# A change to a kernel

A Trainium2 kernel in raw Bass. Each change is traced through the code before it is run; then its result is given, and at the end why.

## The inputs

From the reference program:

~~~python
kernel_name = 'mk_rec_standalone_d1_rec_r8_3d0e9f'
_drawn_inputs = setup_inputs
def setup_inputs(seed: int=0):
    np.random.seed(seed)
    _w = jnp.asarray
    def _rec_inputs():
        import jax
        import jax.numpy as jnp
        _rk = jax.random.key(seed)
        r_inputs = -0.000520686 + 1.00062 * jax.random.normal(jax.random.fold_in(_rk, 1), (512, 256), jnp.float32)
        return r_inputs
    r_inputs = _rec_inputs()
    def _L0_rec_setup():
        import jax, jax.numpy as jnp
        import numpy as np
        NUM_FIELDS = 32
        EMBED_DIM = 64
        CIN_UNITS = [128, 128, 128]
        BATCH = 1024
        key = jax.random.key(seed)
        ks = jax.random.split(key, 9)
        inputs = jax.random.normal(ks[0], (BATCH, NUM_FIELDS * EMBED_DIM), dtype=jnp.float32)
        W1 = jax.random.normal(ks[1], (CIN_UNITS[0], NUM_FIELDS * NUM_FIELDS), dtype=jnp.float32) * 0.02
        b1 = jax.random.normal(ks[2], (CIN_UNITS[0],), dtype=jnp.float32) * 0.02
        W2 = jax.random.normal(ks[3], (CIN_UNITS[1], NUM_FIELDS * CIN_UNITS[0]), dtype=jnp.float32) * 0.02
        b2 = jax.random.normal(ks[4], (CIN_UNITS[1],), dtype=jnp.float32) * 0.02
        W3 = jax.random.normal(ks[5], (CIN_UNITS[2], NUM_FIELDS * CIN_UNITS[1]), dtype=jnp.float32) * 0.02
        b3 = jax.random.normal(ks[6], (CIN_UNITS[2],), dtype=jnp.float32) * 0.02
        fc_W = jax.random.normal(ks[7], (1, sum(CIN_UNITS)), dtype=jnp.float32) * 0.02
        fc_b = jax.random.normal(ks[8], (1,), dtype=jnp.float32) * 0.02
        return {'inputs': inputs, 'W1': W1, 'b1': b1, 'W2': W2, 'b2': b2, 'W3': W3, 'b3': b3, 'fc_W': fc_W, 'fc_b': fc_b}
    _L0_rec_all = _L0_rec_setup()
    _L0_rec_in = {k: v for k, v in _L0_rec_all.items() if k in ('W1', 'b1', 'W2', 'b2', 'W3', 'b3', 'fc_W', 'fc_b')}
    del _L0_rec_all
    return {'r_inputs': r_inputs, 'L0_rec_W1': _L0_rec_in['W1'], 'L0_rec_b1': _L0_rec_in['b1'], 'L0_rec_W2': _L0_rec_in['W2'], 'L0_rec_b2': _L0_rec_in['b2'], 'L0_rec_W3': _L0_rec_in['W3'], 'L0_rec_b3': _L0_rec_in['b3'], 'L0_rec_fc_W': _L0_rec_in['fc_W'], 'L0_rec_fc_b': _L0_rec_in['fc_b']}
def setup_inputs(seed=0):
    import zlib
    import numpy as np
    out = dict(_drawn_inputs(seed))
    spreads = {}
    factors = {}
    for name, (base, spread) in spreads.items():
        noise = np.random.default_rng([zlib.crc32(name.encode()), seed]).standard_normal(out[name].shape)
        drawn = base * np.exp(spread * noise) if base else spread * noise
        out[name] = jnp.asarray(drawn.astype(out[name].dtype))
    for name, factor in factors.items():
        out[name] = (out[name] * factor).astype(out[name].dtype)
    return out
~~~

## The kernel

This version passes the check below. Lines that stand in the diff are not repeated here, as marked.

~~~python
from contextlib import ExitStack
import concourse.bass as bass
from concourse import mybir
P = 128
B = 64
H = 32
D = 64
M = 128
COLS = B * D
N = 512
CHUNKS = COLS // N
J = 4
TILES = 4
HALF = H // 2
HALVES = 2
PER_HALF = TILES // HALVES
PAIRED = 4
EVEN, LIN = TILES, TILES + 2
W_PARTS, A_PARTS = TILES + 2, TILES + 3
TERM_HI, TERM_LO, TERM_HI2, TERMS = 0, 32, 64, 96
# ... lines 21 to 29 stand in the diff
    f32r = mybir.dt.float32r
# ... lines 31 to 39 stand in the diff
            return ctx.enter_context(nc.sbuf_tensor(name, shape, dt))
        def pb(name, shape):
            return ctx.enter_context(nc.psum_tensor(name, shape, f32))
        def sem(name):
            return ctx.enter_context(nc.semaphore(name))
        early = ExitStack()
        def early_sb(name, shape, dt=f32):
            return early.enter_context(nc.sbuf_tensor(name, shape, dt))
        per_chunk = 2 * TILES * N
        early_sb("features_of_chunks_0_to_3", [P, 4 * per_chunk])
        w3_sb = early_sb("w3_sb", [P, H, M])
        w2_sb = early_sb("w2_sb", [P, H * M])
        w1_sb = early_sb("w1_sb", [P, 2, W_PARTS, M])
# ... lines 53 to 65 stand in the diff
        xs = sb("xs", [P, CHUNKS, N], f32r)
        zz = sb("zz", [TERMS, PAIRED, N], f32r)
        x_in = sb("x_in", [P, X_BUFS, N])
        r_in = sb("r_in", [P, 2, TILES, N])
        w1_hi = sb("w1_hi", [P, W_PARTS, M], f32r)
# ... lines 71 to 77 stand in the diff
        vt_sb = sb("vt_sb", [P, M])
        v_st = sb("v_st", [P, V_COLS])
# ... lines 80 to 86 stand in the diff
        total = sb("total", [P, 2, B])
        y_sb = sb("y_sb", [1, B])
        fcb_sb = sb("fcb_sb", [1, 1])
        z_ps = pb("z_ps", [P, TILES, N])
        x1_ps = [pb("x1_ps0", [P, N]), pb("x1_ps1", [P, N])]
        a_ps = [pb("a_ps0", [P, N]), pb("a_ps1", [P, N])]
        vt_ps = a_ps[0][:, 0:M]
        v_ps = a_ps[1][:, 0:P]
        q_ps = a_ps[1][:, N - 1:N]
        y_ps = x1_ps[0][0:1, 0:B]
        x_here = [sem(f"x_here{i}") for i in range(X_BUFS)]
        r_here = [sem(f"r_here{i}") for i in range(2)]
        vec_in, w1_in, x16_in, xp_in = sem("vec_in"), sem("w1_in"), sem("x16_in"), sem("xp_in")
        w3_in = [sem(f"w3_in{i}") for i in range(4)]
        w2_in = [sem(f"w2_in{i}") for i in range(ROUNDS)]
# ... lines 102 to 112 stand in the diff
        vt_ready, vt_saved, v_ready, v_saved = sem("vt_ready"), sem("vt_saved"), sem("v_ready"), sem("v_saved")
        q_ready, q_saved, a_ready, a_saved = sem("q_ready"), sem("q_saved"), sem("a_ready"), sem("a_saved")
# ... lines 115 to 121 stand in the diff
            return HALVES * c + half + 1
        def features_free(engine, c):
            if c == 4:
                engine.wait_ge(vt_ready, 1)
            if c == 5:
                engine.wait_ge(a_ready, ROUNDS)
            if c == 6:
                engine.wait_ge(a_lo_done, 2)
# ... lines 130 to 136 stand in the diff
            def load_x(c):
                if c >= X_BUFS:
                    sp.wait_ge(z_done, count(c - X_BUFS, 1))
                    sp.wait_ge(xs_lo, c - X_BUFS + 1)
                sp.dma_start(x_in[:, c % X_BUFS, :], xl[:, c * N:(c + 1) * N]).then_inc(x_here[c % X_BUFS], 16)
# ... lines 142 to 215 stand in the diff
                    pool.wait_ge(acc_done, c - 1)
                nc.gpsimd.tensor_tensor(x1[:, 0, :], x1[:, 0, :], x1[:, c, :], ALU.add).then_inc(acc_done, 1)
# ... lines 218 to 261 stand in the diff
                    pool.wait_ge(xsum_done, steps)
                dst = xp[:, 0:left, :] if left > 1 else xsum[:, :].rearrange("p (n b) -> p n b", n=1)
# ... lines 264 to 273 stand in the diff
        def _(act):
            def copy(dst, src):
                return nc.scalar.activation(dst, src, ACT.Copy)
            def split_x(c):
                act.wait_ge(x_here[c % X_BUFS], 16 * (c // X_BUFS + 1))
                copy(xs[:, c, :], x_in[:, c % X_BUFS, :]).then_inc(xs_hi, 1)
            def hi(c, half):
# ... lines 281 to 339 stand in the diff
            hi(3, 1)
            split_x(4)
            save_x1(2)
# ... lines 343 to 390 stand in the diff
            def product(c):
                dve.wait_ge(x1_saved, c + 1)
# ... lines 393 to 428 stand in the diff
            nc.vector.tensor_reduce(total[:, 0, :], x1[:, 0, :].rearrange("p (d b) -> p b d", b=B),
                                    axis=AX.X, op=ALU.add).then_inc(total_done, 1)
            product(CHUNKS - 1)
            dve.wait_ge(prod_done, CHUNKS)
# ... lines 433 to 488 stand in the diff
                    pe.wait_ge(w3_in[i // 2], 16)
                for g in range(4):
                    last = nc.tensor.matmul(vt_ps[32 * g:32 * g + 32, :], window[:, H - 1 - i:2 * H - 1 - i],
                                            w3_sb[:, 8 * g + i, :], start=(i == 0), stop=(i == 7))
            last.then_inc(vt_ready, 1)
            x1_half(1, 0)
            pe.wait_ge(ident_done, 2)
            pe.wait_ge(vt_saved, 1)
# ... lines 497 to 508 stand in the diff
                    first = HALF * M * g + N * t
                    last = nc.tensor.matmul(a_ps[t % 2][64 * g:64 * g + 64, :], v_st[:, :],
                                            w2_sb[:, first:first + N], start=True, stop=True)
# ... lines 512 to 530 stand in the diff
            for i in range(2):
                fc = bass.AP(vec[:, :].tensor, 4 + i, [list(vec[:, :].ap[0]), [0, B]])
                nc.tensor.matmul(y_ps, b23[:, i:i + 1], fc, start=(i == 0), stop=False)
            nc.tensor.matmul(y_ps, q_sb[:, :], xsum[:, :], start=False, stop=False)
            a_product(CHUNKS - 1)
            pe.wait_ge(ones_done, 1)
            for i in range(2):
                pe.wait_ge(total_done, i + 1)
                last = nc.tensor.matmul(y_ps, ones[:, :], total[:, i, :], start=False, stop=(i == 1))
            last.then_inc(y_ready, 1)
def fields():
    left = [[h for j in range(J) for h in range(H)] for k in range(TILES)]
    right = [[(h + J * k + j) % H for j in range(J) for h in range(H)] for k in range(TILES)]
    for e in range(2):
        rows = [p // 2 % HALF if p < TERMS and p % 2 == e else None for p in range(P)]
        left.append(rows)
        right.append([None if h is None else h + HALF for h in rows])
    return left, right
def kernel(**inputs):
    import numpy as np
    import concourse.bacc as bacc
    from concourse import mybir as _mybir
    from concourse.bass_utils import run_bass_kernel_spmd
    x = np.ascontiguousarray(np.asarray(inputs["r_inputs"]).reshape(B, H, D).transpose(1, 2, 0).reshape(H, COLS))
    left, right = fields()
    w1_in = np.asarray(inputs["L0_rec_W1"]).reshape(M, H, H)
    w1 = np.zeros((P, 2, W_PARTS, M), np.float32)
    for k in range(W_PARTS):
# ... lines 559 to 565 stand in the diff
        "x": x,
        "xl": np.ascontiguousarray(x[left[0]]),
        "xr": np.ascontiguousarray(x[np.array(right[:TILES])].reshape(TILES, P, CHUNKS, N).transpose(2, 1, 0, 3)),
        "w1": w1,
        "w2": np.ascontiguousarray(inputs["L0_rec_W2"]),
        "w3": np.ascontiguousarray(inputs["L0_rec_W3"]),
        "vecs": np.ascontiguousarray(np.stack([np.asarray(v) for v in vectors], axis=1)),
        "fc_b": np.ascontiguousarray(np.asarray(inputs["L0_rec_fc_b"]).reshape(1, 1)),
    }
    nc = bacc.Bacc("TRN2", target_bir_lowering=False, num_devices=1)
    args = [nc.dram_tensor(n, a.shape, _mybir.dt.from_np(a.dtype), kind="ExternalInput").ap()
            for n, a in arrays.items()]
    args.append(nc.dram_tensor("y", (1, B), _mybir.dt.float32, kind="ExternalOutput").ap())
    cin_kernel(nc, *args)
    r = run_bass_kernel_spmd(nc, [arrays], core_ids=[0])
    return r.results[0]["y"].reshape(B, 1)
~~~

## The check

Each version is built for the chip and then run in the instruction-level simulator with its race detector on. The run must end, and the outputs must be finite and agree with the reference within bounds. A version can fail by a data race, a semaphore race, a deadlock, NaN or inf, wrong values, a read of memory that it has not written, or a refusal by the build. The simulator fills memory that was never written with NaN and refuses most reads of bytes that still belong to an earlier tile.

## Change 1, to the kernel above

~~~diff
--- before.py
+++ after.py
@@ -21,9 +21,8 @@
 PICKED = 4
 X_BUFS = 3
 ROUNDS = 4
-SHIFT0 = H - 1
-SHIFTS = SHIFT0 + H + HALF
-FC2_COL = H + HALF
+EXT = H + HALF
+FC2_COL = EXT - 1
 V_COLS = 64
 def cin_kernel(nc, x, xl, xr, w1, w2, w3, vecs, fc_b, out):
     f32 = mybir.dt.float32
@@ -31,9 +30,7 @@
     ALU = mybir.AluOpType
     ACT = mybir.ActivationFunctionType
     AX = mybir.AxisListType
-    by_l = nc.dram_tensor("a_by_left", (SHIFTS * H, M), f32, kind="Internal").ap()
-    by_r = nc.dram_tensor("a_by_right", ((H + HALF) * H, M), f32, kind="Internal").ap()
-    by_fc2 = nc.dram_tensor("w2_by_fc2", (H, M), f32, kind="Internal").ap()
+    scratch = nc.dram_tensor("a_by_fields", (EXT * EXT, M), f32, kind="Internal").ap()
     ctx = ExitStack()
     with ctx:
         def sb(name, shape, dt=f32):
@@ -53,13 +50,12 @@
         f1 = early_sb("f1", [P, A_PARTS, M])
         f2 = early_sb("f2", [P, W_PARTS, M])
         early_sb("rest_of_chunk_6", [P, per_chunk - (3 * W_PARTS + A_PARTS) * M])
-        xa16 = early_sb("xa16", [P, N])
-        xb16 = early_sb("xb16", [P, N])
+        x16 = early_sb("x16", [P, 2, N])
         z16_hi = early_sb("z16_hi", [P, N], f32r)
         z16_lo = early_sb("z16_lo", [P, N], f32r)
         at_sb = early_sb("at_sb", [P, ROUNDS, N])
-        early_sb("x1_of_chunks_0_to_5", [P, 6 * N])
-        xp = early_sb("xp", [P, D // 4, B])
+        early_sb("x1_of_chunks_0_to_2", [P, 3 * N])
+        z_b = early_sb("z_b", [P, 2, PER_HALF, N])
         early.close()
         feat = sb("feat", [P, CHUNKS, 2, TILES, N], f32r)
         x1 = sb("x1", [P, CHUNKS, N])
@@ -71,7 +67,7 @@
         w1_lo = sb("w1_lo", [P, TILES, M], f32r)
         a_hi = sb("a_hi", [P, A_PARTS, M], f32r)
         a_lo = sb("a_lo", [P, TILES, M], f32r)
-        pick32 = sb("pick32", [P, H + HALF])
+        pick32 = sb("pick32", [P, EXT])
         pick = sb("pick", [P, TILES, P], f32r)
         ident = sb("ident", [P, P])
         window = sb("window", [P, 2 * H - 1])
@@ -80,7 +76,6 @@
         v_rep = sb("v_rep", [P, H, 4])
         vec = sb("vec", [P, 6])
         b23 = sb("b23", [P, 2])
-        once = sb("once", [P, 1])
         q_sb = sb("q_sb", [P, 1])
         ones = sb("ones", [P, 1])
         xsum = sb("xsum", [P, B])
@@ -102,11 +97,12 @@
         zz_in, out_done = sem("zz_in"), sem("out_done")
         a_out, f_main_in, f_rest_in = sem("a_out"), sem("f_main_in"), sem("f_rest_in")
         xs_hi, xs_lo, picked = sem("xs_hi"), sem("xs_lo"), sem("picked")
-        z_done, hi_done, lo_done = sem("z_done"), sem("hi_done"), sem("lo_done")
+        z_done, hi_done = sem("z_done"), sem("hi_done")
+        lo_done = [sem("lo_done_a"), sem("lo_done_b")]
         z16_done, hi16_done, lo16_done, xsum_done = sem("z16_done"), sem("hi16_done"), sem("lo16_done"), sem("xsum_done")
         pick32_done, pick_done = sem("pick32_done"), sem("pick_done")
         ident_done, ones_done, window_done = sem("ident_done"), sem("ones_done"), sem("window_done")
-        zeros_done, once_done = sem("zeros_done"), sem("once_done")
+        zeros_done, fcb_in = sem("zeros_done"), sem("fcb_in")
         fc2_done, b23_done = sem("fc2_done"), sem("b23_done")
         w_sum, w_hi_done, w_lo_done = sem("w_sum"), sem("w_hi_done"), sem("w_lo_done")
         f_sum, a_hi_done, a_lo_done = sem("f_sum"), sem("a_hi_done"), sem("a_lo_done")
@@ -115,7 +111,7 @@
         x1_ready, x1_saved = sem("x1_ready"), sem("x1_saved")
         b_ready, prod_done, acc_done = sem("b_ready"), sem("prod_done"), sem("acc_done")
         total_done, y_ready, y_done = sem("total_done"), sem("y_ready"), sem("y_done")
-        A_OUT = 16 * 7
+        ZEROS, A_OUT, F_MAIN, F_REST = 4, 16 * 3, 16 * 2 * J, 16 * 5
         def of_half(half):
             return slice(half * PER_HALF, (half + 1) * PER_HALF)
         def count(c, half):
@@ -130,7 +126,12 @@
                 engine.wait_ge(w_lo_done, 2)
             if c == 7:
                 engine.wait_ge(zz_in, 48)
+                engine.wait_ge(xsum_done, 4)
                 engine.wait_ge(a_out, A_OUT)
+        def z_of(c, half):
+            if half == 0:
+                return z_ps[:, of_half(0), :]
+            return z_b[:, c % 2, :, :] if c < PICKED else r_in[:, c % 2, of_half(1), :]
         block = ctx.enter_context(nc.Block())
         @block.sync
         def _(sp):
@@ -142,74 +143,75 @@
             def load_right(c):
                 if c >= PICKED + 2:
                     sp.wait_ge(z_done, count(c - 2, 1))
+                    sp.wait_ge(hi_done, count(c - 2, 1))
+                    sp.wait_ge(lo_done[1], c - 1)
                 sp.dma_start(r_in[:, c % 2, :, :], xr[c]).then_inc(r_here[c % 2], 16)
+            def load_w3(i):
+                part = slice(i * 2 * M, (i + 1) * 2 * M)
+                sp.dma_start(w3_sb[:, :, :].rearrange("q (g i) o -> q g (i o)", g=4)[:, :, part],
+                             w3.rearrange("q (g io) -> q g io", g=4)[:, :, part]).then_inc(w3_in[i], 16)
+            def load_w2(t):
+                part = slice(t * N, (t + 1) * N)
+                sp.dma_start(w2_sb[:, :].rearrange("o (g n) -> o g n", g=2)[:, :, part],
+                             w2.rearrange("o (g n) -> o g n", g=2)[:, :, part]).then_inc(w2_in[t], 16)
+            def store_a(rows, g, left):
+                sp.dma_start(bass.AP(scratch.tensor, left * M, [[EXT * M, rows], [1, HALF * M]]),
+                             at_sb[64 * g:64 * g + rows, :, :].rearrange("r t n -> r (t n)")).then_inc(a_out, 16)
             load_x(0)
+            sp.dma_start(vec[:, :], vecs).then_inc(vec_in, 16)
             sp.dma_start(w1_sb[:, :, :, :], w1).then_inc(w1_in, 16)
-            sp.dma_start(xa16[:, :], x[0:HALF, :].rearrange("h (c n) -> (h c) n", n=N)).then_inc(x16_in, 16)
-            sp.dma_start(xb16[:, :], x[HALF:H, :].rearrange("h (c n) -> (h c) n", n=N)).then_inc(x16_in, 16)
-            sp.dma_start(vec[:, :], vecs).then_inc(vec_in, 16)
-            sp.dma_start(fcb_sb[:, :], fc_b).then_inc(vec_in, 16)
-            w3_by_column = w3_sb[:, :, :].rearrange("q (g i) o -> q g (i o)", g=4)
-            w3_from = w3.rearrange("q (g io) -> q g io", g=4)
-            for i in range(4):
-                part = slice(i * 2 * M, (i + 1) * 2 * M)
-                sp.dma_start(w3_by_column[:, :, part], w3_from[:, :, part]).then_inc(w3_in[i], 16)
-                if i == 0:
-                    load_x(1)
-            w2_by_half = w2_sb[:, :].rearrange("o (g n) -> o g n", g=2)
-            w2_from = w2.rearrange("o (g n) -> o g n", g=2)
+            load_x(1)
+            load_w3(0)
+            load_w3(1)
+            load_x(2)
+            sp.dma_start(x16[:, 0, :], x[0:HALF, :].rearrange("h (c n) -> (h c) n", n=N)).then_inc(x16_in, 16)
+            sp.dma_start(x16[:, 1, :], x[HALF:H, :].rearrange("h (c n) -> (h c) n", n=N)).then_inc(x16_in, 16)
+            load_w3(2)
+            load_w3(3)
             for t in range(ROUNDS):
-                part = slice(t * N, (t + 1) * N)
-                sp.dma_start(w2_by_half[:, :, part], w2_from[:, :, part]).then_inc(w2_in[t], 16)
+                load_w2(t)
                 if t == 1:
-                    load_x(2)
-            for row, part, done in ((TERM_HI, z16_hi, hi16_done), (TERM_HI2, z16_hi, hi16_done),
-                                    (TERM_LO, z16_lo, lo16_done)):
-                sp.wait_ge(done, 1)
-                sp.dma_start(zz[row:row + H, :, :].bitcast(f32), part[:, :].bitcast(f32)).then_inc(zz_in, 16)
+                    load_x(3)
             load_right(PICKED)
-            load_x(3)
-            sp.dma_start(xp[:, :, :].rearrange("p d b -> p (d b)"),
+            sp.wait_ge(lo16_done, 1)
+            sp.dma_start(x16[:, :, :].rearrange("p g n -> p (g n)"),
                          x.rearrange("h (c n) -> (h c) n", c=4)).then_inc(xp_in, 16)
+            load_x(4)
+            sp.dma_start(fcb_sb[:, :], fc_b).then_inc(fcb_in, 16)
             sp.wait_ge(a_saved, ROUNDS)
-            for g in range(2):
-                to = bass.AP(by_l.tensor, (SHIFT0 * H + (0 if g == 0 else HALF)) * M, [[H * M, H], [(1 - H) * M, HALF], [1, M]])
-                sp.dma_start(to, at_sb[64 * g + HALF * g:64 * g + HALF * g + H, :, :].rearrange(
-                    "r t (i m) -> r (t i) m", m=M)).then_inc(a_out, 16)
-            for g in range(2):
-                sp.dma_start(by_fc2[HALF * g:HALF * g + HALF, :],
-                             at_sb[64 * g + FC2_COL:64 * g + FC2_COL + 1, :, :].rearrange(
-                                 "r t (i m) -> r (t i) m", m=M)).then_inc(a_out, 16)
+            store_a(EXT, 0, 0)
+            store_a(EXT, 1, HALF)
+            store_a(H, 0, H)
             load_right(PICKED + 1)
-            load_x(4)
-            sp.wait_ge(zeros_done, 4)
+            load_x(5)
+            sp.wait_ge(zeros_done, ZEROS)
             sp.wait_ge(a_out, A_OUT)
-            sp.dma_start(f1[:, 0:TILES, :], bass.AP(by_l.tensor, SHIFT0 * H * M,
-                                                    [[M, P], [P * M, TILES], [1, M]])).then_inc(f_main_in, 16)
             for j in range(J):
-                sp.dma_start(f2[H * j:H * j + H, 0:TILES, :],
-                             bass.AP(by_r.tensor, H * j * M, [[(H + 1) * M, H], [P * M, TILES], [1, M]])
-                             ).then_inc(f_main_in, 16)
-            sp.dma_start(f1[0:TERMS, LIN, :], bass.AP(by_fc2.tensor, 0, [[0, 3], [M, H], [1, M]])).then_inc(f_rest_in, 16)
+                rows = slice(H * j, H * j + H)
+                sp.dma_start(f1[rows, 0:TILES, :], bass.AP(
+                    scratch.tensor, EXT * j * M, [[(EXT + 1) * M, H], [EXT * J * M, TILES], [1, M]])).then_inc(f_main_in, 16)
+                k = 1 if j == 0 else 0
+                sp.dma_start(f2[rows, k:TILES, :], bass.AP(
+                    scratch.tensor, (J * k + j) * M, [[(EXT + 1) * M, H], [J * M, TILES - k], [1, M]])).then_inc(f_main_in, 16)
+            sp.dma_start(f1[0:TERMS, LIN, :], bass.AP(
+                scratch.tensor, FC2_COL * EXT * M, [[0, 3], [M, H], [1, M]])).then_inc(f_rest_in, 16)
             for e in range(2):
-                for f, of, first, step in ((f1, by_l, (SHIFT0 + HALF) * H, 1), (f2, by_r, HALF * H, H + 1)):
-                    sp.dma_start(f[e:TERMS:2, EVEN + e, :], bass.AP(of.tensor, first * M,
-                                                                    [[0, 3], [step * M, HALF], [1, M]])).then_inc(f_rest_in, 16)
-            load_x(5)
+                for f, first in ((f1, HALF * EXT), (f2, HALF)):
+                    sp.dma_start(f[e:TERMS:2, EVEN + e, :], bass.AP(
+                        scratch.tensor, first * M, [[0, 3], [(EXT + 1) * M, HALF], [1, M]])).then_inc(f_rest_in, 16)
             for c in range(PICKED + 2, CHUNKS):
+                load_x(c)
                 load_right(c)
-                load_x(c)
             sp.wait_ge(y_done, 1)
             sp.dma_start(out, y_sb[:, :]).then_inc(out_done, 16)
             sp.wait_ge(out_done, 16)
         @block.gpsimd
         def _(pool):
-            def split_x(c):
-                pool.wait_ge(x_here[c % X_BUFS], 16 * (c // X_BUFS + 1))
-                pool.wait_ge(xs_hi, c + 1)
-                rows = slice(TERM_LO, TERM_LO + H)
-                nc.gpsimd.tensor_tensor(xs[rows, c, :], x_in[rows, c % X_BUFS, :], xs[rows, c, :].bitcast(f32),
-                                        ALU.subtract).then_inc(xs_lo, 1)
+            def lo(c):
+                features_free(pool, c)
+                pool.wait_ge(hi_done, count(c, 1))
+                nc.gpsimd.tensor_tensor(feat[:, c, 1, of_half(1), :], z_of(c, 1),
+                                        feat[:, c, 0, of_half(1), :].bitcast(f32), ALU.subtract).then_inc(lo_done[1], 1)
             def gather(c):
                 pool.wait_ge(prod_done, c + 1)
                 if c > 1:
@@ -218,44 +220,37 @@
             nc.gpsimd.memset(pick32[:, :], 0.0).then_inc(pick32_done, 1)
             for i, base in enumerate((0, H, -H)):
                 pool.wait_ge(pick32_done, i + 1)
-                nc.gpsimd.affine_select(out=pick32[0:2 * H, :], in_=pick32[0:2 * H, :], compare_op=ALU.not_equal,
-                                        fill=1.0, base=base, pattern=[[-1, H + HALF]],
+                nc.gpsimd.affine_select(out=pick32[:, :], in_=pick32[:, :], compare_op=ALU.not_equal,
+                                        fill=1.0, base=base, pattern=[[-1, EXT]],
                                         channel_multiplier=1).then_inc(pick32_done, 1)
-            nc.gpsimd.memset(once[:, :], 1.0).then_inc(once_done, 1)
-            pool.wait_ge(once_done, 1)
-            nc.gpsimd.memset(once[0:H, :], 0.0).then_inc(once_done, 1)
             nc.gpsimd.memset(window[:, :], 0.0).then_inc(zeros_done, 1)
             nc.gpsimd.memset(v_st[:, :], 0.0).then_inc(zeros_done, 1)
-            nc.gpsimd.memset(f1[:, TILES:, :], 0.0).then_inc(zeros_done, 1)
-            nc.gpsimd.memset(f2[:, TILES:, :], 0.0).then_inc(zeros_done, 1)
+            nc.gpsimd.memset(f1[:, EVEN:LIN, :], 0.0).then_inc(zeros_done, 1)
+            nc.gpsimd.memset(f2[:, :, :], 0.0).then_inc(zeros_done, 1)
             nc.gpsimd.memset(ones[:, :], 1.0).then_inc(ones_done, 1)
             nc.gpsimd.memset(ident[:, :], 0.0).then_inc(ident_done, 1)
             pool.wait_ge(ident_done, 1)
             nc.gpsimd.affine_select(out=ident[:, :], in_=ident[:, :], compare_op=ALU.not_equal, fill=1.0,
                                     base=0, pattern=[[-1, P]], channel_multiplier=1).then_inc(ident_done, 1)
-            pool.wait_ge(x16_in, 32)
-            nc.gpsimd.tensor_tensor(xa16[:, :], xa16[:, :], xb16[:, :], ALU.mult).then_inc(z16_done, 1)
-            pool.wait_ge(z16_done, 1)
-            split_x(1)
-            pool.wait_ge(hi16_done, 1)
-            pool.wait_ge(xs_lo, 2)
-            nc.gpsimd.tensor_tensor(z16_lo[:, :], xa16[:, :], z16_hi[:, :].bitcast(f32),
-                                    ALU.subtract).then_inc(lo16_done, 1)
-            pool.wait_ge(vec_in, 32)
+            pool.wait_ge(vec_in, 16)
             pool.wait_ge(zeros_done, 2)
             nc.gpsimd.tensor_copy(window[:, H - 1:H], vec[:, 5:6]).then_inc(window_done, 1)
             nc.gpsimd.tensor_copy(v_st[:, FC2_COL:FC2_COL + 1], vec[:, 4:5]).then_inc(fc2_done, 1)
-            pool.wait_ge(lo16_done, 1)
-            pool.wait_ge(window_done, 1)
-            pool.wait_ge(fc2_done, 1)
-            split_x(2)
-            split_x(3)
-            pool.wait_ge(xs_lo, 4)
             nc.gpsimd.tensor_scalar(b23[:, :], vec[:, 1:3], float(D), 0.0, ALU.mult, ALU.add).then_inc(b23_done, 1)
-            pool.wait_ge(b23_done, 1)
-            split_x(4)
+            pool.wait_ge(w1_in, 16)
+            nc.gpsimd.tensor_tensor(w1_sb[:, 0, :, :], w1_sb[:, 0, :, :], w1_sb[:, 1, :, :], ALU.add).then_inc(w_sum, 1)
+            pool.wait_ge(x16_in, 32)
+            nc.gpsimd.tensor_tensor(x16[:, 0, :], x16[:, 0, :], x16[:, 1, :], ALU.mult).then_inc(z16_done, 1)
+            lo(0)
+            pool.wait_ge(z16_done, 1)
+            pool.wait_ge(hi16_done, 1)
+            nc.gpsimd.tensor_tensor(z16_lo[:, :], x16[:, 0, :], z16_hi[:, :].bitcast(f32),
+                                    ALU.subtract).then_inc(lo16_done, 1)
+            lo(1)
+            lo(2)
+            lo(3)
             pool.wait_ge(xp_in, 16)
-            pool.wait_ge(xs_lo, 5)
+            xp = x16[:, :, :].rearrange("p g (d b) -> p (g d) b", b=B)
             left, steps = D // 8, 0
             while left:
                 if steps:
@@ -264,10 +259,8 @@
                 nc.gpsimd.tensor_tensor(dst, xp[:, 0:left, :], xp[:, left:2 * left, :],
                                         ALU.add).then_inc(xsum_done, 1)
                 left, steps = left // 2, steps + 1
-            pool.wait_ge(xsum_done, 4)
-            for c in range(5, CHUNKS):
-                split_x(c)
-            pool.wait_ge(xs_lo, CHUNKS)
+            for c in range(4, CHUNKS):
+                lo(c)
             for c in range(1, CHUNKS - 1):
                 gather(c)
         @block.scalar
@@ -281,59 +274,53 @@
                 if half == 0:
                     features_free(act, c)
                 act.wait_ge(z_done, count(c, half))
-                copy(feat[:, c, 0, of_half(half), :], z_ps[:, of_half(half), :]).then_inc(hi_done, 1)
+                copy(feat[:, c, 0, of_half(half), :], z_of(c, half)).then_inc(hi_done, 1)
             def save_x1(c):
                 act.wait_ge(x1_ready, c + 1)
-                if c == 6:
-                    act.wait_ge(xsum_done, 4)
                 nc.scalar.activation(x1[:, c, :], x1_ps[c % 2][:, :], ACT.Identity,
                                      bias=vec[:, 0:1]).then_inc(x1_saved, 1)
             def save_a(t):
                 act.wait_ge(a_ready, t + 1)
                 copy(at_sb[:, t, :], a_ps[t % 2][:, :]).then_inc(a_saved, 1)
-            def store_by_right(g, left, right, rows):
-                first = 64 * g + right
-                to = bass.AP(by_r.tensor, (H * left + right) * M, [[M, rows], [H * M, HALF], [1, M]])
-                act.dma_start(to, at_sb[first:first + rows, :, :].rearrange(
-                    "r t (i m) -> r (t i) m", m=M)).then_inc(a_out, 16)
+            def spread16(row, part, done):
+                act.wait_ge(done, 1)
+                act.dma_start(zz[row:row + H, :, :].bitcast(f32), part[:, :].bitcast(f32)).then_inc(zz_in, 16)
             split_x(0)
             act.wait_ge(pick32_done, 4)
             shifted = bass.AP(pick32[:, :].tensor, 0, [list(pick32[:, :].ap[0]), [J, TILES], [1, J], [1, H]])
             copy(pick[:, :, :].rearrange("p k (j h) -> p k j h", j=J), shifted).then_inc(pick_done, 1)
-            act.wait_ge(w_sum, 2)
+            split_x(1)
+            hi(0, 0)
+            act.wait_ge(w_sum, 1)
             copy(w1_hi[:, :, :], w1_sb[:, 0, :, :]).then_inc(w_hi_done, 1)
-            hi(0, 0)
             hi(0, 1)
-            split_x(1)
             act.wait_ge(z16_done, 1)
-            copy(z16_hi[:, :], xa16[:, :]).then_inc(hi16_done, 1)
+            copy(z16_hi[:, :], x16[:, 0, :]).then_inc(hi16_done, 1)
+            split_x(2)
+            spread16(TERM_HI, z16_hi, hi16_done)
+            spread16(TERM_HI2, z16_hi, hi16_done)
             hi(1, 0)
+            split_x(3)
             act.wait_ge(vt_ready, 1)
             copy(vt_sb[:, :], vt_ps).then_inc(vt_saved, 1)
             hi(1, 1)
-            split_x(2)
+            spread16(TERM_LO, z16_lo, lo16_done)
             act.wait_ge(v_ready, 1)
-            act.wait_ge(fc2_done, 1)
+            act.wait_ge(zeros_done, 2)
             v_by_field = v_ps.rearrange("o (g c) -> o g c", g=4)[:, :, 0:8]
             copy(v_st[:, 0:H].rearrange("o (g c) -> o g c", g=4), v_by_field).then_inc(v_saved, 1)
-            copy(v_st[:, H:H + HALF].rearrange("o (g c) -> o g c", g=2), v_by_field[:, 0:2, :]).then_inc(v_saved, 1)
+            copy(v_st[:, H:H + 8], v_by_field[:, 0, :]).then_inc(v_saved, 1)
+            copy(v_st[:, H + 8:H + 15], v_by_field[:, 1, 0:7]).then_inc(v_saved, 1)
+            hi(2, 0)
+            save_a(0)
+            save_a(1)
+            hi(2, 1)
+            save_a(2)
+            save_a(3)
             act.wait_ge(v_saved, 1)
             copy(v_rep[:, :, :], v_st[:, 0:H].rearrange("o (h r) -> o h r", r=1).to_broadcast(
                 [P, H, 4])).then_inc(v_saved, 1)
-            act.wait_ge(q_ready, 1)
-            copy(q_sb[:, :], q_ps).then_inc(q_saved, 1)
-            save_a(0)
-            save_a(1)
-            hi(2, 0)
-            save_a(2)
-            save_a(3)
-            act.wait_ge(a_saved, ROUNDS)
-            store_by_right(0, 0, 0, HALF)
-            store_by_right(1, HALF, 0, H)
-            store_by_right(0, H, HALF, HALF)
-            hi(2, 1)
-            split_x(3)
-            act.wait_ge(vec_in, 32)
+            act.wait_ge(vec_in, 16)
             save_x1(0)
             save_x1(1)
             hi(3, 0)
@@ -343,48 +330,60 @@
             hi(4, 0)
             hi(4, 1)
             split_x(5)
+            act.wait_ge(q_ready, 1)
+            copy(q_sb[:, :], q_ps).then_inc(q_saved, 1)
+            save_x1(3)
+            hi(5, 0)
+            hi(5, 1)
+            save_x1(4)
+            act.wait_ge(f_sum, 1)
+            copy(a_hi[:, 0:TILES, :], f1[:, 0:TILES, :]).then_inc(a_hi_done, 1)
             act.wait_ge(f_sum, 2)
-            copy(a_hi[:, :, :], f1[:, :, :]).then_inc(a_hi_done, 1)
-            save_x1(3)
-            for c in range(5, CHUNKS):
-                hi(c, 0)
-                hi(c, 1)
-                if c + 1 < CHUNKS:
-                    split_x(c + 1)
-                save_x1(c - 1)
-            save_x1(CHUNKS - 1)
+            copy(a_hi[0:TERMS, TILES:, :], f1[0:TERMS, TILES:, :]).then_inc(a_hi_done, 1)
+            split_x(6)
+            hi(6, 0)
+            hi(6, 1)
+            split_x(7)
+            save_x1(5)
+            hi(7, 0)
+            hi(7, 1)
+            save_x1(6)
+            save_x1(7)
         @block.vector
         def _(dve):
+            def split_x(c):
+                dve.wait_ge(x_here[c % X_BUFS], 16 * (c // X_BUFS + 1))
+                dve.wait_ge(xs_hi, c + 1)
+                rows = slice(TERM_LO, TERM_LO + H)
+                nc.vector.tensor_tensor(xs[rows, c, :], x_in[rows, c % X_BUFS, :], xs[rows, c, :].bitcast(f32),
+                                        ALU.subtract).then_inc(xs_lo, 1)
             def mult(c, half):
                 tiles = of_half(half)
                 dve.wait_ge(x_here[c % X_BUFS], 16 * (c // X_BUFS + 1))
                 if c < PICKED:
                     dve.wait_ge(picked, count(c, half))
                     right = z_ps[:, tiles, :]
+                    if half == 1 and c >= 2:
+                        dve.wait_ge(hi_done, count(c - 2, 1))
+                        dve.wait_ge(lo_done[1], c - 1)
                 else:
                     dve.wait_ge(r_here[c % 2], 16 * ((c - PICKED) // 2 + 1))
                     right = r_in[:, c % 2, tiles, :]
-                if c >= 1:
-                    dve.wait_ge(hi_done, count(c - 1, half))
-                    dve.wait_ge(lo_done, count(c - 1, half))
+                    if half == 0:
+                        dve.wait_ge(hi_done, count(c - 1, 0))
+                        dve.wait_ge(lo_done[0], c)
                 left = x_in[:, c % X_BUFS, :].rearrange("p (k n) -> p k n", k=1).to_broadcast([P, PER_HALF, N])
-                nc.vector.tensor_tensor(z_ps[:, tiles, :], left, right, ALU.mult).then_inc(z_done, 1)
-            def lo(c, half):
-                tiles = of_half(half)
-                if half == 0:
-                    features_free(dve, c)
-                dve.wait_ge(z_done, count(c, half))
-                dve.wait_ge(hi_done, count(c, half))
-                nc.vector.tensor_tensor(feat[:, c, 1, tiles, :], z_ps[:, tiles, :],
-                                        feat[:, c, 0, tiles, :].bitcast(f32), ALU.subtract).then_inc(lo_done, 1)
-            def both_orders(dst, other, done):
-                nc.vector.scalar_tensor_tensor(out=dst[:, 0, :], in0=dst[:, 0, :], scalar=once[:, 0:1],
-                                               in1=other[:, 0, :], op0=ALU.mult, op1=ALU.add).then_inc(done, 1)
-                nc.vector.tensor_tensor(dst[:, 1:W_PARTS, :], dst[:, 1:W_PARTS, :], other[:, 1:, :],
-                                        ALU.add).then_inc(done, 1)
-            def weights_lo(whole, main_hi, main_lo, done):
+                nc.vector.tensor_tensor(z_of(c, half), left, right, ALU.mult).then_inc(z_done, 1)
+            def lo(c):
+                features_free(dve, c)
+                dve.wait_ge(z_done, count(c, 0))
+                dve.wait_ge(hi_done, count(c, 0))
+                nc.vector.tensor_tensor(feat[:, c, 1, of_half(0), :], z_of(c, 0),
+                                        feat[:, c, 0, of_half(0), :].bitcast(f32), ALU.subtract).then_inc(lo_done[0], 1)
+            def main_lo(whole, main_hi, main_lo, done):
                 nc.vector.tensor_tensor(main_lo[:, :, :], whole[:, 0:TILES, :], main_hi[:, 0:TILES, :].bitcast(f32),
                                         ALU.subtract).then_inc(done, 1)
+            def rest_lo(whole, main_hi, done):
                 rows = slice(TERM_HI2, TERMS)
                 nc.vector.tensor_tensor(main_hi[rows, EVEN:, :], whole[rows, EVEN:, :],
                                         main_hi[rows, EVEN:, :].bitcast(f32), ALU.subtract).then_inc(done, 1)
@@ -393,36 +392,41 @@
                 dve.wait_ge(b_ready, c + 1)
                 nc.vector.scalar_tensor_tensor(out=x1[:, c, :], in0=a_ps[c % 2][:, :], scalar=vec[:, 3:4],
                                                in1=x1[:, c, :], op0=ALU.add, op1=ALU.mult).then_inc(prod_done, 1)
-            dve.wait_ge(x_here[0], 16)
-            dve.wait_ge(xs_hi, 1)
-            rows = slice(TERM_LO, TERM_LO + H)
-            nc.vector.tensor_tensor(xs[rows, 0, :], x_in[rows, 0, :], xs[rows, 0, :].bitcast(f32),
-                                    ALU.subtract).then_inc(xs_lo, 1)
-            dve.wait_ge(once_done, 2)
-            dve.wait_ge(w1_in, 16)
-            both_orders(w1_sb[:, 0, :, :], w1_sb[:, 1, :, :], w_sum)
+            split_x(0)
             mult(0, 0)
+            split_x(1)
             mult(0, 1)
-            dve.wait_ge(w_sum, 2)
             dve.wait_ge(w_hi_done, 1)
-            weights_lo(w1_sb[:, 0, :, :], w1_hi, w1_lo, w_lo_done)
-            lo(0, 0)
-            lo(0, 1)
-            for c in range(1, CHUNKS):
+            main_lo(w1_sb[:, 0, :, :], w1_hi, w1_lo, w_lo_done)
+            lo(0)
+            rest_lo(w1_sb[:, 0, :, :], w1_hi, w_lo_done)
+            split_x(2)
+            for c in range(1, 6):
                 mult(c, 0)
                 mult(c, 1)
-                lo(c, 0)
-                if c == 4:
-                    dve.wait_ge(f_main_in, 16 * 5)
-                    dve.wait_ge(f_rest_in, 16 * 5)
-                    both_orders(f1, f2, f_sum)
-                lo(c, 1)
-                if c == 4:
-                    dve.wait_ge(f_sum, 2)
-                    dve.wait_ge(a_hi_done, 1)
-                    weights_lo(f1, a_hi, a_lo, a_lo_done)
-                if c >= 6:
-                    product(c - 6)
+                lo(c)
+                if c + 2 < 6:
+                    split_x(c + 2)
+            dve.wait_ge(f_main_in, F_MAIN)
+            nc.vector.tensor_tensor(f1[:, 0:TILES, :], f1[:, 0:TILES, :], f2[:, 0:TILES, :], ALU.add).then_inc(f_sum, 1)
+            dve.wait_ge(f_rest_in, F_REST)
+            nc.vector.tensor_tensor(f1[0:TERMS, EVEN:LIN, :], f1[0:TERMS, EVEN:LIN, :], f2[0:TERMS, EVEN:, :],
+                                    ALU.add).then_inc(f_sum, 1)
+            dve.wait_ge(a_hi_done, 1)
+            main_lo(f1, a_hi, a_lo, a_lo_done)
+            mult(6, 0)
+            dve.wait_ge(f_sum, 2)
+            dve.wait_ge(a_hi_done, 2)
+            rest_lo(f1, a_hi, a_lo_done)
+            split_x(6)
+            mult(6, 1)
+            lo(6)
+            product(0)
+            mult(7, 0)
+            split_x(7)
+            mult(7, 1)
+            product(1)
+            lo(7)
             for c in range(2, CHUNKS - 1):
                 product(c)
             dve.wait_ge(acc_done, CHUNKS - 2)
@@ -433,56 +437,67 @@
             nc.vector.tensor_reduce(total[:, 1, :], x1[:, CHUNKS - 1, :].rearrange("p (d b) -> p b d", b=B),
                                     axis=AX.X, op=ALU.add).then_inc(total_done, 1)
             dve.wait_ge(y_ready, 1)
+            dve.wait_ge(fcb_in, 16)
             nc.vector.tensor_scalar(y_sb[:, :], y_ps, fcb_sb[:, 0:1], 0.0, ALU.add, ALU.add).then_inc(y_done, 1)
         @block.tensor
         def _(pe):
             def pick_right(c, half):
                 if half == 0:
                     pe.wait_ge(xs_lo, c + 1)
-                if c >= 1:
-                    pe.wait_ge(lo_done, count(c - 1, half))
+                if c >= 1 and half == 0:
+                    pe.wait_ge(lo_done[0], c)
+                if c >= 1 and half == 1:
+                    pe.wait_ge(z_done, count(c - 1, 1))
                 for k in range(half * PER_HALF, (half + 1) * PER_HALF):
-                    last = nc.tensor.matmul(z_ps[:, k, :], pick[:, k, :], xs[:, c, :], start=True, stop=True)
+                    last = nc.tensor.matmul(z_ps[:, k, :], pick[0:2 * H, k, :], xs[0:2 * H, c, :], start=True, stop=True)
                 last.then_inc(picked, 1)
-            def main_terms(bank, c, half, high, low, between=None):
+            def main_terms(bank, c, half, high, low, high_done, low_done, between=None):
                 pe.wait_ge(hi_done, count(c, half))
+                pe.wait_ge(*high_done)
                 tiles = range(half * PER_HALF, (half + 1) * PER_HALF)
                 for k in tiles:
                     nc.tensor.matmul(bank, high[:, k, :], feat[:, c, 0, k, :], start=(k == 0), stop=False)
+                pe.wait_ge(*low_done)
+                for k in tiles:
                     nc.tensor.matmul(bank, low[:, k, :], feat[:, c, 0, k, :], start=False, stop=False)
-                pe.wait_ge(lo_done, count(c, half))
                 if between is not None:
                     pick_right(between, half)
+                pe.wait_ge(lo_done[half], c + 1)
                 for k in tiles:
                     nc.tensor.matmul(bank, high[:, k, :], feat[:, c, 1, k, :], start=False, stop=False)
             def x1_half(c, half):
                 if c >= 2 and half == 0:
                     pe.wait_ge(x1_saved, c - 1)
-                main_terms(x1_ps[c % 2][:, :], c, half, w1_hi, w1_lo, c + 1 if c + 1 < PICKED else None)
-            def x1_main(c):
-                x1_half(c, 0)
-                x1_half(c, 1)
+                main_terms(x1_ps[c % 2][:, :], c, half, w1_hi, w1_lo, (w_hi_done, 1), (w_lo_done, 1),
+                           c + 1 if c + 1 < PICKED else None)
             def x1_tail(c):
                 if c == 0:
                     pe.wait_ge(zz_in, 48)
+                    pe.wait_ge(w_lo_done, 2)
                 nc.tensor.matmul(x1_ps[c % 2][:, :], w1_hi[0:TERMS, EVEN + c // PAIRED, :], zz[:, c % PAIRED, :],
                                  start=False, stop=True).then_inc(x1_ready, 1)
+            def x1_product(c):
+                x1_half(c, 0)
+                x1_half(c, 1)
+                x1_tail(c)
             def a_product(c):
                 bank = a_ps[c % 2][:, :]
                 if c >= 2:
                     pe.wait_ge(prod_done, c - 1)
+                if c == 1:
+                    pe.wait_ge(q_saved, 1)
                 for half in range(HALVES):
-                    main_terms(bank, c, half, a_hi, a_lo)
+                    main_terms(bank, c, half, a_hi, a_lo, (a_hi_done, 1), (a_lo_done, 1))
                 pe.wait_ge(xs_lo, c + 1)
+                pe.wait_ge(a_lo_done, 2)
                 nc.tensor.matmul(bank, a_hi[0:TERMS, LIN, :], xs[0:TERMS, c, :], start=False, stop=False)
                 nc.tensor.matmul(bank, a_hi[0:TERMS, EVEN + c // PAIRED, :], zz[:, c % PAIRED, :],
                                  start=False, stop=True).then_inc(b_ready, 1)
             pe.wait_ge(pick_done, 1)
             pick_right(0, 0)
             pick_right(0, 1)
-            pe.wait_ge(w_hi_done, 1)
-            pe.wait_ge(w_lo_done, 2)
-            x1_main(0)
+            x1_half(0, 0)
+            x1_half(0, 1)
             pe.wait_ge(window_done, 1)
             for i in range(8):
                 if i % 2 == 0:
@@ -497,12 +512,9 @@
             nc.tensor.transpose(v_ps, vt_sb[:, :], ident[:, :]).then_inc(v_ready, 1)
             x1_half(1, 1)
             pe.wait_ge(v_saved, 3)
-            nc.tensor.matmul(q_ps, v_rep[:, :, :].rearrange("p h r -> p (h r)"), vec[:, 1:2],
-                             start=True, stop=True).then_inc(q_ready, 1)
+            pe.wait_ge(fc2_done, 1)
             for t in range(ROUNDS):
                 pe.wait_ge(w2_in[t], 16)
-                if t == 1:
-                    pe.wait_ge(q_saved, 1)
                 if t >= 2:
                     pe.wait_ge(a_saved, t - 1)
                 for g in range(2):
@@ -512,19 +524,21 @@
                 last.then_inc(a_ready, 1)
             x1_tail(0)
             x1_tail(1)
-            x1_main(2)
-            x1_tail(2)
-            x1_main(3)
-            x1_tail(3)
-            pe.wait_ge(a_hi_done, 1)
-            pe.wait_ge(a_lo_done, 2)
+            x1_product(2)
+            x1_product(3)
+            pe.wait_ge(a_saved, ROUNDS)
+            pe.wait_ge(v_saved, 4)
+            nc.tensor.matmul(q_ps, v_rep[:, :, :].rearrange("p h r -> p (h r)"), vec[:, 1:2],
+                             start=True, stop=True).then_inc(q_ready, 1)
+            x1_product(4)
+            x1_product(5)
             a_product(0)
             a_product(1)
-            for c in range(2, CHUNKS - 2):
-                x1_main(c + 2)
-                x1_tail(c + 2)
+            x1_product(6)
+            a_product(2)
+            x1_product(7)
+            for c in range(3, CHUNKS - 1):
                 a_product(c)
-            a_product(CHUNKS - 2)
             pe.wait_ge(x1_saved, CHUNKS - 1)
             pe.wait_ge(b23_done, 1)
             pe.wait_ge(xsum_done, 4)
@@ -559,7 +573,8 @@
         for p in range(P):
             if left[k][p] is not None:
                 w1[p, 0, k] = w1_in[:, left[k][p], right[k][p]]
-                w1[p, 1, k] = w1_in[:, right[k][p], left[k][p]]
+                if left[k][p] != right[k][p]:
+                    w1[p, 1, k] = w1_in[:, right[k][p], left[k][p]]
     vectors = [inputs["L0_rec_b1"], inputs["L0_rec_b2"], inputs["L0_rec_b3"]]
     vectors += list(np.asarray(inputs["L0_rec_fc_W"]).reshape(3, M))
     arrays = {
~~~

### Trace

1. The hunks, in order.
 - Constants: `EXT` = 48, `FC2_COL` = 47. Three DRAM scratch tensors become one `scratch` of 48*48 rows.
 - Early buffers: `x16` [P,2,512] replaces `xa16`, `xb16` and `xp`. `z_b` [P,2,2,512] is laid over part of `x1`.
 - `pick32` changes shape and `once` goes.
 - Semaphores: `lo_done` becomes a pair, `fcb_in` is new, and the totals are named.
 - `features_free` gains `xsum_done`, and `z_of` is new.
 - SP: loads are reordered, `store_a` is new, and the `f1`/`f2` gathers are new.
 - Pool: takes `lo` for half 1 and the W1 sum, and loses `split_x`.
 - ACT: new order, `spread16`, and `v_st` saved in three copies.
 - DVE: takes `split_x`, keeps `lo` for half 0, and gets a new order.
 - PE: waits move into `main_terms`, `q_ps` moves later, and products are reordered.
 - Host: the diagonal of `w1` part 1 stays zero.

2. Is the early layout still aligned with `feat` and `x1`? In elements, chunk 4 is `w3_sb` (4096) and chunk 5 is `w2_sb` (4096). Chunk 6 is 1536+896+768+896 = 4096. Chunk 7 is `x16` 1024, `z16_hi` 512, `z16_lo` 512, `at_sb` 2048 = 4096. Then comes 3*512 of padding, and `z_b` (2048) covers `x1` chunks 3 to 6. `save_x1(3)` waits `x1_ready` 4. PE gives that after `pe.wait_ge(lo_done[half], c + 1)` with half 1, c = 3, so Pool has finished with `z_b`. The alias is ordered.

3. Chunk 7 reuse: can `feat[7]` overwrite live bytes? `zz_in` 48 covers three DMAs out of `z16_hi`/`z16_lo`. `xsum_done` 4 matches left = 8, 4, 2, 1. `A_OUT` 48 matches three `store_a` calls. Covered.

4. Scratch indexing. `store_a(EXT,0,0)`, `store_a(EXT,1,16)` and `store_a(H,0,32)` fill rows 0..47 at columns 0..31, and rows 0..31 at columns 32..47. The `f1` gather reads row 4k+j+h, at most 46, column h. The `f2` gather reads row h, column 4k+j+h, at most 46. The LIN row is 47, columns 0..31. All these are written. The j = 0, k = 0 block of `f2` is skipped and stays zero from `nc.gpsimd.memset(f2[:, :, :], 0.0)`. `F_MAIN` = 128 is eight DMAs, and `F_REST` = 80 is five.

5. Is Pool given a PSUM operand? `lo` on Pool uses `z_of(c, 1)`, which is `z_b` or `r_in`, both SBUF. The Trainium skill says on its PSUM page that GpSimd cannot touch PSUM; this code keeps to that.

6. `z_ps` reuse. `pick_right(c, 0)` waits `lo_done[0]` c, and DVE's `lo` itself waited for `hi_done`. `pick_right(c, 1)` waits `z_done` for (c-1, 1), the only reader of those two banks. No two engines meet in a bank here.

7. Opening trips, with semaphore values.
 - ACT `split_x(0)` sets `xs_hi` 1, and DVE `split_x(0)` sets `xs_lo` 1.
 - PE picks (0,0) and (0,1). DVE `mult(0,0)` sets `z_done` 1.
 - ACT `split_x(1)` sets `xs_hi` 2, and DVE `split_x(1)` and `mult(0,1)` follow, `z_done` 2.
 - Pool's W1 sum needs only DMAs. ACT then gives `w_hi_done` 1, and DVE runs `main_lo`, `lo(0)` and `rest_lo`.
 - DVE `split_x(2)` needs `xs_hi` 3. ACT `split_x(2)` comes after `hi(0,1)` and `z16_hi`; Pool's `z16_done` precedes its `lo(0)`, so it arrives.

 This stretch runs.

8. DVE loop, c = 1: `mult(1,0)`, `mult(1,1)`, `lo(1)` bring `z_done` to 4. Then `if c + 2 < 6: split_x(c + 2)` runs `split_x(3)`, which needs `xs_hi` 4. ACT's `split_x(3)` stands after `hi(1,0)`, which needs `z_done` 3. Its `x_here[0]` at 32 needs `load_x(3)`, which waits `z_done` 2 and `xs_lo` 1. This trip completes.

9. DVE loop, c = 2: `mult(2,0)` and `mult(2,1)` bring `z_done` to 6, then `lo(2)`. Next comes `split_x(4)`, whose `dve.wait_ge(xs_hi, c + 1)` asks for `xs_hi` ≥ 5. Where does ACT give the fifth increment? Only ACT's `split_x` increments `xs_hi`. Its calls before this point are 0, 1, 2 and 3. After `save_x1(0)` and `save_x1(1)` the ACT stream reads `hi(3, 0)`, then the unchanged lines `hi(3, 1)`, `split_x(4)`, `save_x1(2)`.

10. What does ACT need to reach `split_x(4)`? `hi(3, 0)` does `act.wait_ge(z_done, count(c, half))`, which is 2*3+0+1 = 7. `hi(3, 1)` needs 8. `z_done` is incremented only in DVE's `mult`, and the seventh increment is `mult(3, 0)`, the first instruction of trip c = 3, behind `split_x(4)` on the same in-order queue.
 - DVE: stopped at `xs_hi` 5, with `xs_hi` at 4.
 - ACT: stopped at or before `z_done` 7, with `z_done` at 6.

 Each waits for an increment that the other issues later.

11. Could another line break the cycle? Pool's `split_x` is removed, and it never raised `xs_hi`. Neither PE nor SP raises `xs_hi` or `z_done`. The unchanged ACT lines are printed in full between the two ACT hunks, and no second `split_x(4)` stands before them. In the previous version the low part of `split_x(4)` was on Pool, so DVE could go on to `mult(3, 0)`. Moving it onto DVE closed the cycle. Trip c = 3 has the same shape: `split_x(5)` wants `xs_hi` 6, while ACT's `split_x(5)` follows `hi(4, 1)`, `z_done` 10.

12. Remaining places, briefly. `v_saved` 3 before round 0 protects `v_ps` in `a_ps[1]`. `q_ps` is written after `a_saved` 4, and `a_product(1)` waits `q_saved`. `load_right(c)` for c ≥ 6 waits `z_done`, `hi_done` and `lo_done[1]` for c-2, which covers the in-place products in `r_in`. No race is found on these paths.

13. Weighing: the cycle between DVE `split_x(4)` and ACT `hi(3, 0)` holds on every schedule, since both queues issue in order and each semaphore has one source. No earlier race, illegal operand or unwritten read was found. The forecast is a deadlock in the third chunk.

Verdict before the run: it deadlocks (chance of passing: 3 in 100).

### Result

The version deadlocked.

~~~text
DeadlockException: Deadlock detected!
simulate(): machine quiescent with 15 timeline(s) still parked — deadlock:
  Core 0: ACT waits for DVE, DVE waits for ACT.
  Core 0: ACT is stuck at I-259 (Activation, kernel.py:269): z_done (Sem125) is 6 and must be >= 7. DVE I-362 (TensorTensor, kernel.py:376) would add 1, but comes 2 instructions after I-359, where DVE is stuck; 9 more instructions would add to it.
  Core 0: 
~~~

## Trying a fix

Steps 9 to 11 found this fault: DVE's I-359 is the `xs_hi` wait of `split_x(4)`, ACT's I-259 is `hi(3, 0)` with `z_done` 6 of 7, and I-362 is `mult(3, 0)`. The repair tried here places each later low part behind the products that ACT needs first.

~~~diff
--- before.py
+++ after.py
@@ -406,6 +406,6 @@
                 mult(c, 1)
                 lo(c)
-                if c + 2 < 6:
-                    split_x(c + 2)
+                if 2 <= c < 5:
+                    split_x(c + 1)
             dve.wait_ge(f_main_in, F_MAIN)
             nc.vector.tensor_tensor(f1[:, 0:TILES, :], f1[:, 0:TILES, :], f2[:, 0:TILES, :], ALU.add).then_inc(f_sum, 1)
~~~

`split_x(4)` now follows `mult(3, 1)` and `split_x(5)` follows `mult(4, 1)`, so `z_done` reaches 8 and 10 first. `split_x(3)` moves behind `lo(2)`; `pick_right(3, 0)` needs that `lo` anyway. Chunks 3 to 5 still get one increment each, and `load_x(7)` gets its `xs_lo` 5. The later waits, traced in order, close no new cycle. A race or a wrong value hidden by the deadlock remains the risk. Chance of passing: 85 in 100.

The patched version passed the check.

The pass confirms, in the simulator and not on a chip, that the patch cures the cycle. The message stops DVE at I-359 but names no wait there; the `xs_hi` wait is the code's reading. Given up is part of the look-ahead: `split_x(3)` now stands behind chunk 2's products. Moving ACT's `split_x(4)` and `split_x(5)` ahead of `hi(3, 0)` and `hi(4, 0)` would also break these two cycles by the code; that was not run.

## Why change 1 failed

The deciding rule comes from the code's waits and from the Trainium skill's PSUM page, where VectorE and ScalarE queues are strict FIFO: a wait at the head of a queue holds back all that stands behind it. In the kernel before, Pool did the low part of these chunks, so DVE could go on to the next products. A chip would hang too (not run).

The trace in hindsight. Steps 9 and 10 decided it, and the run bears them out. The message's "9 more" fits the ten `mult` calls left in chunks 3 to 7. Step 11's second cycle, `split_x(5)` against `hi(4, 1)`, was never reached in the failing run; the printed repair moves that call too. The pass of the patched version supports the findings of steps 2, 3, 6 and 12 only for the simulator. Step 1 is wrong in one item: `pick32` keeps its shape, since `EXT` is `H + HALF`; what changes is that `affine_select` now covers all its partitions instead of the first `2 * H`. The verdict does not rest on it.

To carry over. When work moves onto another in-order engine queue, list for each moved wait the instructions that its producer must pass first, and check that none of them waits, directly or through another queue, for something issued behind the moved wait on the receiving queue. Run every trip of a look-ahead loop, since here the first trip ran and the second closed the cycle.
